# A change to a kernel

A Trainium2 kernel in Tile for eight cores. Each change is traced through the code before it is run; then its result is given, and at the end why.

## The inputs

From the reference program:

~~~python
kernel_name = 'mk_adj_preln_d2_adj_r2_bd4ff5'
~~~

The reference program's inputs, by name, type and shape, before any split over the cores:

~~~text
x: bfloat16 [16, 512, 128]
adj: bfloat16 [512, 512]
L0_gnn_Wg0: bfloat16 [128, 128]
L0_gnn_bg0: bfloat16 [128]
L0_gnn_Wg1: bfloat16 [128, 128]
L0_gnn_bg1: bfloat16 [128]
L0_gnn_Wih: bfloat16 [4, 512, 128]
L0_gnn_Whh: bfloat16 [4, 512, 128]
L0_gnn_bih: bfloat16 [4, 512]
L0_gnn_bhh: bfloat16 [4, 512]
L1_gnn_W1: bfloat16 [256, 128]
L1_gnn_b1: bfloat16 [256]
L1_gnn_g1: bfloat16 [256]
L1_gnn_be1: bfloat16 [256]
L1_gnn_W2: bfloat16 [128, 256]
L1_gnn_b2: bfloat16 [128]
L1_gnn_g2: bfloat16 [128]
L1_gnn_be2: bfloat16 [128]
~~~

## The kernel

This version passes the check below. Parts that the changes do not touch are left out, as marked.

~~~python
import concourse.tile as tile
from concourse import bass, mybir
from concourse.libnrt import PhysicalAddress, get_dma_mask_from_physical, logical_to_physical_core_id
from concourse.masks import make_identity
BF = mybir.dt.bfloat16
F32 = mybir.dt.float32
ACT = mybir.ActivationFunctionType
ALU = mybir.AluOpType
NB = 2
T = 512
D = 128
EPS = 1e-5
GROUPS = [list(range(8))]
SLOT_GATE = [1, 0, 2, 3]
def input_shard_spec() -> dict[str, tuple]:
    return {"x": (("core_a", "core_b", "hbm"), None, None)}
class Plan:
    HOP = {"PE": 0.2, "A": 0.16, "V": 0.12, "G": 0.12, "D": 0.0}
    def __init__(self):
        self.ops = []
        self.banks = {}
    def op(self, eng, fn, *deps, need=None, frees=None, bonus=0.0, rel=0.0):
        o = dict(id=len(self.ops), eng=eng, fn=fn, deps=[], need=need, frees=frees, end=None, bonus=bonus, rel=rel)
        for d in deps:
            o["deps"].extend(d if isinstance(d, list) else [d])
        self.ops.append(o)
        return o
    def load(self, at):
        o = self.op({"D": 0.0}, None)
        o.update(start=at, end=at, on="D")
        return o
    def hop(self, d, on):
        return 0.0 if d["on"] == on else self.HOP[d["on"]]
# ... lines 34 to 48 left out
        order = []
# ... lines 50 to 96 left out
def kernel(tc: tile.TileContext, ins: dict, outs: list) -> None:
    nc = tc.nc
    out = outs[0]
    V, S, G, PE = nc.vector, nc.scalar, nc.gpsimd, nc.tensor
    with tc.sbuf_pool(name="cst", bufs=1) as cst, tc.sbuf_pool(name="wk", bufs=2) as wk, tc.psum_pool(
        name="ps", bufs=1
    ) as pp:
        P = pp.tile([128, 8, 512], F32, name="P")
        PB = P[:].bitcast(BF)
        xt = cst.tile([128, NB, 4, D], BF, name="xt")
        xv = ins["x"][:].rearrange("b (p c) f -> p b c f", c=4)
        adj = cst.tile([128, 4, T], BF, name="adj")
        av = ins["adj"][:].rearrange("(i p) s -> p i s", p=128)
        wg = cst.tile([128, 2, D], BF, name="wg")
        wih = cst.tile([128, 4, 4, D], BF, name="wih")
        whh = cst.tile([128, 3, 4, D], BF, name="whh")
        w1 = cst.tile([128, 2, D], BF, name="w1")
        w2 = cst.tile([128, 256], BF, name="w2")
        bgr = cst.tile([1, D], BF, name="bgr")
        bg1 = cst.tile([128, D], BF, name="bg1")
        bl = cst.tile([128, 4, D], BF, name="bl")
        gb = cst.tile([128, 6], BF, name="gb")
        ident = cst.tile([128, 128], BF, name="ident")
        ones = cst.tile([128, 512], BF, name="ones")
        epst = cst.tile([128, 1], F32, name="epst")
        neghalf = cst.tile([128, 8], F32, name="neghalf")
        scr = cst.tile([128, 4], F32, name="scr")
        oh8 = cst.tile([128, 4], BF, name="oh8")
        onehot = cst.tile([128, 4, 256], BF, name="onehot")
        negones = cst.tile([128, 1], BF, name="negones")
        h0 = cst.tile([128, NB, 4, D], BF, name="h0")
        adjT = cst.tile([128, 4, T], BF, name="adjT")
        rsum = cst.tile([1, T], BF, name="rsum")
        wihT = cst.tile([128, 4, 4, D], BF, name="wihT")
        whhT = cst.tile([128, 3, 4, D], BF, name="whhT")
        w12 = cst.tile([128, 4, D], BF, name="w12")
        dg = cst.tile([128, 4, 128], BF, name="dg")
        dgf = cst.tile([128, 4, 128], BF, name="dgf")
        deg = cst.tile([128, 4], F32, name="deg")
        dinv = cst.tile([128, 4], F32, name="dinv")
        dB = cst.tile([128, T], BF, name="dB")
        ahT = cst.tile([128, 4, T], BF, name="ahT")
        hA = [cst.tile([128, T], BF, name=f"hA{b}") for b in range(NB)]
        hB = [cst.tile([128, T], BF, name=f"hB{b}") for b in range(NB)]
        hD = [cst.tile([128, 128], BF, name=f"hD{b}") for b in range(NB)]
        f = cst.tile([128, NB, 4, D], BF, name="f")
        st1 = cst.tile([128, 2, NB, 6], F32, name="st1")
        zb = cst.tile([128, NB, 2, T], BF, name="zb")
        H = [slice(0, 256), slice(256, 512)]
# ... lines 146 to 163 left out
        G.memset(bl[:], 0.0)
        V.memset(ones[:, 256:512], 1.0)
        nc.sync.dma_start(out=bl[0:4], in_=ins["L0_gnn_bih"][:].rearrange("l (g j) -> g l j", g=4))
        nc.sync.dma_start(out=bl[4:8], in_=ins["L0_gnn_bhh"][:].rearrange("l (g j) -> g l j", g=4))
# ... lines 168 to 175 left out
        nc.sync.dma_start(out=gb[:, 5:6], in_=ins["L1_gnn_be2"][:].unsqueeze(1))
        S.activation(scr[:, 0:1], epst[:], ACT.Sqrt)
        for k in range(12):
            PE.matmul(P[:, 6, 256:512], lhsT=ones[:, 0:128], rhs=ones[:, 0:256], start=True, stop=True)
        G.tensor_tensor(oh8[:], ident[:, 0:4], ident[:, 4:8], ALU.add)
        G.tensor_scalar(oh8[:, 2:3], oh8[:, 2:3], 2.0, None, ALU.mult)
        for s in range(4):
            g = SLOT_GATE[s]
            G.tensor_copy(onehot[:, s, :], oh8[:, g : g + 1].to_broadcast([128, 256]))
        G.memset(negones[:], -1.0)
        pl = Plan()
        BATCH, HALF = 1.0, 0.5
        op = pl.op
        MM = 0.0005
        d_x = [pl.load(2.5), pl.load(3.8)]
        d_adj = [pl.load(3.6), pl.load(4.7)]
        d_wg0, d_wih0, d_wg1, d_bl = pl.load(5.0), pl.load(5.7), pl.load(6.3), pl.load(6.8)
        d_w = {}
        for l in range(1, 4):
            d_w[l] = [pl.load(6.9 + 1.46 * (l - 1) + 0.73), pl.load(6.9 + 1.46 * l)]
        d_w12 = [pl.load(11.6), pl.load(11.8)]
        def copy(e, dst, src, relu=False):
            if e == "A":
                S.activation(dst, src, ACT.Relu if relu else ACT.Copy)
            elif relu:
                V.tensor_scalar(dst, src, 0.0, None, ALU.max)
            else:
                V.tensor_copy(dst, src)
        st = [wk.tile([128, 4, 6], F32, name=f"st{b}") for b in range(NB)]
        mv = [wk.tile([128, 4, 2], F32, name=f"mv{b}") for b in range(NB)]
        sd = [wk.tile([128, 4], F32, name=f"sd{b}") for b in range(NB)]
        r = [wk.tile([128, 4], F32, name=f"r{b}") for b in range(NB)]
        nm = [wk.tile([128, 4], F32, name=f"nm{b}") for b in range(NB)]
        def adjbank(i):
            return PB[:, i // 2, 512 * (i % 2) : 512 * (i % 2) + 512]
        def adj_pe(e, i):
            for c in range(4):
                PE.transpose(adjbank(i)[:, 128 * c : 128 * c + 128], adj[:, i, c::4], ident[:])
        def rsum_pe(e, i):
            sl = slice(128 * i, 128 * i + 128)
            for c in range(4):
                PE.matmul(P[0:1, 2, sl], lhsT=ones[:, 0:1], rhs=adjT[:, c, sl], start=c == 0, stop=c == 3)
        def ln1_norm(e, b, c):
            o, i, nm_, r_ = h0[:, b, c, :], xt[:, b, c, :], nm[b][:, c : c + 1], r[b][:, c : c + 1]
            if e == "A":
                S.activation(o, i, ACT.Relu, bias=nm_, scale=r_)
            elif e == "G":
                G.tensor_scalar(o, i, r_, nm_, ALU.mult, ALU.add)
            else:
                V.tensor_scalar(o, i, mv[b][:, c, 0:1], r_, ALU.subtract, ALU.mult)
        o_adjT = []
        for i in range(4):
            a_ = op({"PE": 0.3}, lambda e, i=i: adj_pe(e, i), d_adj[i // 2])
            o_adjT.append(
                op(
                    {"A": 0.48, "V": 0.34},
                    lambda e, i=i: copy(e, adjT[:, :, 128 * i : 128 * i + 128], adjbank(i).rearrange("p (c t) -> p c t", c=4)),
                    a_,
                )
            )
        o_rs = [op({"PE": 0.28}, lambda e, i=i: rsum_pe(e, i), o_adjT[i]) for i in range(4)]
        o_rsum = op({"A": 0.48}, lambda e: S.activation(rsum[:], P[0:1, 2, :], ACT.Copy), o_rs)
        o_h0 = []
        o_sq = []
        for b in range(NB):
            bo = BATCH * (1 - b)
            ss = [op({"V": 0.202}, lambda e, b=b, c=c: V.bn_stats(st[b][:, c, :], xt[:, b, c, :]), d_x[b], bonus=bo) for c in range(4)]
            aa = [op({"V": 0.075}, lambda e, b=b, c=c: V.bn_aggr(mv[b][:, c, :], st[b][:, c, :]), ss[c], bonus=bo) for c in range(4)]
            q_ = op({"A": 0.19}, lambda e, b=b: S.activation(sd[b][:], mv[b][:, :, 1], ACT.Sqrt, bias=epst[:]), aa, bonus=bo)
            o_sq.append(q_)
            q_ = op({"V": 0.094}, lambda e, b=b: V.reciprocal(r[b][:], sd[b][:]), q_, bonus=bo)
            n_ = op({"V": 0.073}, lambda e, b=b: V.scalar_tensor_tensor(nm[b][:], mv[b][:, :, 0], -1.0, r[b][:], ALU.mult, ALU.mult), q_, bonus=bo)
            nn = [op({"G": 0.421}, lambda e, b=b, c=c: ln1_norm(e, b, c), n_, bonus=bo) for c in (2, 3)]
            nn += [op({"V": 0.223}, lambda e, b=b, c=c: ln1_norm(e, b, c), n_, bonus=bo) for c in (0, 1)]
            o_h0.append(
                [
                    op({"V": 0.135}, lambda e, b=b: V.tensor_scalar(h0[:, b, 0:2], h0[:, b, 0:2], 0.0, None, ALU.max), nn, bonus=bo),
                    op({"V": 0.135}, lambda e, b=b: V.tensor_scalar(h0[:, b, 2:4], h0[:, b, 2:4], 0.0, None, ALU.max), nn, bonus=bo),
                ]
            )
        o_tab = op({"A": 1.38}, lambda e: S.activation(scr[:, 1:2], epst[:], ACT.Sigmoid), o_sq)
        def wtrans(bank, off, src):
            for s in range(4):
                PE.transpose(PB[:, bank, off + 128 * s : off + 128 * s + 128], src[:, SLOT_GATE[s], :], ident[:])
        def dbl(e, ap):
            (V if e == "V" else G).tensor_scalar(ap, ap, 2.0, None, ALU.mult)
        o_wT = {}
        last7 = []
        for l in range(4):
            ev = []
            srcs = [(wih[:, l], wihT[:, l])] if l == 0 else [(wih[:, l], wihT[:, l]), (whh[:, l - 1], whhT[:, l - 1])]
            for k, (s_, d_) in enumerate(srcs):
                ld = d_wih0 if l == 0 else d_w[l][k]
                sc_ = op({"V": 0.102}, lambda e, s_=s_: dbl(e, s_[:, 2, :]), ld, bonus=0 if l < 2 else -5)
                tr_ = op({"PE": 0.28}, lambda e, s_=s_, k=k: wtrans(7, 512 * k, s_), sc_, last7[k : k + 1] if l else [], rel=(0, 0, 18, 25)[l])
                ev.append(
                    op(
                        {"A": 0.48, "V": 0.34},
                        lambda e, d_=d_, k=k: copy(e, d_.rearrange("p s j -> p (s j)"), PB[:, 7, 512 * k : 512 * k + 512]),
                        tr_,
                    )
                )
            o_wT[l] = ev
            last7 = ev if l else ev + ev
        def w12_pe(e):
            for i in range(2):
                PE.transpose(PB[:, 7, 128 * i : 128 * i + 128], w1[:, i, :], ident[:])
                PE.transpose(PB[:, 7, 256 + 128 * i : 384 + 128 * i], w2[:, 128 * i : 128 * i + 128], ident[:])
        w_ = op({"PE": 0.28}, w12_pe, d_w12, last7, rel=29)
        o_w12 = op({"V": 0.34}, lambda e: V.tensor_copy(w12[:].rearrange("p i f -> p (i f)"), PB[:, 7, 0:512]), w_)
        ag = [wk.tile([128, T], BF, name=f"ag{b}") for b in range(NB)]
        h1 = [wk.tile([128, T], BF, name=f"h1{b}") for b in range(NB)]
        m1 = [wk.tile([128, 4, D], BF, name=f"m1{b}") for b in range(NB)]
        WB = [5, 2]
        def g_agg(lhs, b, k):
            for c in range(4):
                PE.matmul(P[:, 3 + b, H[k]], lhsT=lhs[:, c, :], rhs=adjT[:, c, H[k]], start=c == 0, stop=c == 3)
        def g_b0(e, b):
            PE.matmul(P[:, WB[b], :], lhsT=bgr[:], rhs=rsum[:], start=True, stop=False, skip_group_check=True)
        def g_w0(e, b, k):
            PE.matmul(P[:, WB[b], H[k]], lhsT=wg[:, 0, :], rhs=ag[b][:, H[k]], start=False, stop=True, skip_group_check=True)
        def g_m1(e, b):
            for c in range(4):
                PE.matmul(P[:, b, 128 * c : 128 * c + 128], lhsT=h1[b][:, c::4], rhs=wg[:, 1, :], start=True, stop=True)
        def m1_evac(b, k):
            o_, i_ = m1[b][:, 2 * k : 2 * k + 2, :], P[:, b, H[k]].rearrange("p (c f) -> p c f", c=2)
            V.tensor_tensor(o_, i_, bg1[:].unsqueeze(1).to_broadcast([128, 2, D]), ALU.add)
        EV = {"A": 0.27, "V": 0.335}
        o_hA = [[None, None] for _ in range(NB)]
        o_m1ev = []
        for b in range(NB):
            agv = []
            bo = BATCH * (1 - b)
            for k in range(2):
                a_ = op({"PE": 0.45}, lambda e, b=b, k=k: g_agg(h0[:, b], b, k), o_h0[b], o_adjT[2 * k : 2 * k + 2], bonus=bo)
                agv.append(op(EV, lambda e, b=b, k=k: copy(e, ag[b][:, H[k]], P[:, 3 + b, H[k]]), a_, bonus=bo))
            b_ = op({"PE": 0.25}, lambda e, b=b: g_b0(e, b), o_rsum, d_wih0, bonus=bo)
            h1v = []
            for k in range(2):
                a_ = op({"PE": 0.13}, lambda e, b=b, k=k: g_w0(e, b, k), b_, agv[k], d_wg0, bonus=bo)
                h1v.append(op(EV, lambda e, b=b, k=k: copy(e, h1[b][:, H[k]], P[:, WB[b], H[k]], True), a_, bonus=bo))
            a_ = op({"PE": 0.25}, lambda e, b=b: g_m1(e, b), o_adjT, h1v, d_wg1, bonus=bo)
            mve = [op({"V": 0.335}, lambda e, b=b, k=k: m1_evac(b, k), a_, bonus=bo) for k in range(2)]
            o_m1ev.append(mve)
            for k in range(2):
                a_ = op({"PE": 0.45}, lambda e, b=b, k=k: g_agg(m1[b], b, k), mve, agv, bonus=bo)
                o_hA[b][k] = op(EV, lambda e, b=b, k=k: copy(e, hA[b][:, H[k]], P[:, 3 + b, H[k]], True), a_, bonus=bo)
        def deg_pe(e, c):
            o_ = P[:, 6, c : c + 1]
            for k in range(4):
                PE.matmul(o_, lhsT=adjT[:, k, c::4], rhs=ones[:, 0:1], start=k == 0, stop=False, skip_group_check=True)
            for k in range(4):
                PE.matmul(o_, lhsT=adj[:, k, c::4], rhs=ones[:, 0:1], start=False, stop=False, skip_group_check=True)
            PE.matmul(o_, lhsT=dg[:, c, :], rhs=negones[:], start=False, stop=True, skip_group_check=True)
        def dB_pe(e):
            for c in range(4):
                PE.matmul(P[:, 6, c::4], lhsT=ones[:, 0:128], rhs=dgf[:, c, :], start=True, stop=True, skip_group_check=True)
        dd = []
        prev = []
        for c in range(4):
            a_ = op({"G": 0.383}, lambda e, c=c: G.tensor_tensor(dg[:, c, :], adjT[:, c, c::4], ident[:], ALU.mult), o_adjT)
            prev = [op({"PE": 0.4}, lambda e, c=c: deg_pe(e, c), a_, prev, rel=8 + 5 * c)]
            dd += prev
        a_ = op({"V": 0.08}, lambda e: V.tensor_scalar(deg[:], P[:, 6, 0:4], 1.0, None, ALU.add), dd)
        o_dinv = op({"G": 0.99}, lambda e: G.tensor_tensor(dinv[:], deg[:], neghalf[:, 0:4], ALU.pow), a_)
        dgs = [op({"G": 0.421}, lambda e, c=c: G.tensor_scalar(dgf[:, c, :], ident[:], dinv[:, c : c + 1], None, ALU.mult), o_dinv) for c in range(4)]
        a_ = o_dBpe = op({"PE": 0.28}, dB_pe, dgs)
        o_dB = op({"A": 0.48, "V": 0.6}, lambda e: copy(e, dB[:], P[:, 6, :]), a_)
        o_ah = []
        for c in range(4):
            a_ = op({"V": 0.335}, lambda e, c=c: V.tensor_tensor(ahT[:, c, :], adjT[:, c, :], dB[:], ALU.mult), o_dB, bonus=-3)
            o_ah.append(op({"G": 0.383}, lambda e, c=c: G.tensor_tensor(ahT[:, c, c::4], ahT[:, c, c::4], dgf[:, c, :], ALU.add), a_))
        P6 = P[:, 0:6, :].rearrange("p k n -> p (k n)")
        STREAMS = [(0, 0), (0, 1), (1, 0), (1, 1)]
        def i_bias(it):
            l, N, W, s0 = it["l"], it["N"], it["W"], it["s0"]
            it["pv"] = P6[:, 512 * it["bank"] : 512 * it["bank"] + 4 * W].rearrange("p (s n) -> p s n", s=4)
            per = min(4, 512 // W)
            for a in range(4 // per):
                lo, hi = max(a * per, s0), (a + 1) * per
                PE.matmul(it["pv"][:, lo:hi, 0:N], lhsT=bl[:, l, :], rhs=onehot[:, lo:hi, 0:N], start=True, stop=False, skip_group_check=True)
        def i_x(it):
            for s in range(it["s0"], 4):
                PE.matmul(
                    it["pv"][:, s, 0 : it["N"]], lhsT=wihT[:, it["l"], s, :], rhs=it["x"], start=False, stop=it["first"], skip_group_check=True
                )
        def i_h(it):
            for s in range(4):
                PE.matmul(
                    it["pv"][:, s, 0 : it["N"]], lhsT=whhT[:, it["l"] - 1, s, :], rhs=it["prev"]["h"], start=False, stop=True, skip_group_check=True
                )
        def i_sig(it):
            N, s0 = it["N"], it["s0"]
            it["t"] = wk.tile([128, 4, it["W"]], BF, name="t" + it["nm"])
            S.activation(it["t"][:, s0:4, 0:N], it["pv"][:, s0:4, 0:N], ACT.Sigmoid)
        def i_u(it):
            N, t = it["N"], it["t"]
            it["u"] = wk.tile([128, it["W"]], BF, name=("C" if it["first"] else "u") + it["nm"])
            V.scalar_tensor_tensor(it["u"][:, 0:N], t[:, 2, 0:N], 0.5, t[:, 1, 0:N], ALU.subtract, ALU.mult)
            if it["first"]:
                it["C"] = it["u"]
        def i_v(e, it):
            N = it["N"]
            it["v"] = wk.tile([128, it["W"]], BF, name="v" + it["nm"])
            (G if e == "G" else V).tensor_tensor(it["v"][:, 0:N], it["t"][:, 0, 0:N], it["prev"]["C"][:, 0:N], ALU.mult)
        def i_c(it):
            N = it["N"]
            it["C"] = wk.tile([128, it["W"]], BF, name="C" + it["nm"])
            V.tensor_tensor(it["C"][:, 0:N], it["v"][:, 0:N], it["u"][:, 0:N], ALU.add)
        def i_tanh(it):
            N = it["N"]
            it["k"] = wk.tile([128, it["W"]], BF, name="k" + it["nm"])
            S.activation(it["k"][:, 0:N], it["C"][:, 0:N], ACT.Tanh, scale=2.0)
        def i_out(it):
            N = it["N"]
            if it["ho"] is None:
                it["h"] = wk.tile([128, it["W"]], BF, name="h" + it["nm"])[:, 0:N]
            else:
                it["h"] = it["ho"]
            V.tensor_tensor(it["h"], it["t"][:, 3, 0:N], it["k"][:, 0:N], ALU.mult)
# ... lines 396 to 439 left out
        st2n = cst.tile([128, NB, 4, 6], F32, name="st2n")
        mv2n = cst.tile([128, NB, 4, 2], F32, name="mv2n")
        r2 = cst.tile([128, NB, 4], F32, name="r2")
        nb2 = cst.tile([128, NB, 4], F32, name="nb2")
        sd3 = cst.tile([128, NB], F32, name="sd3")
        def x2_bank(e, b):
            PE.matmul(P[:, 6 + b, :], lhsT=ident[:], rhs=xt[:, b], start=True, stop=False, skip_group_check=True)
        def x2_pe(e, b, c):
            src = hB[b][:, c::4] if c < 3 else hD[b][:]
            PE.matmul(P[:, 6 + b, 128 * c : 128 * c + 128], lhsT=src, rhs=ident[:], start=False, stop=True, skip_group_check=True)
        def ln2_stats(e, b, c):
            V.bn_stats(st2n[:, b, c, :], P[:, 6 + b, 128 * c : 128 * c + 128])
            V.bn_aggr(mv2n[:, b, c, :], st2n[:, b, c, :])
        def ln2_pow(e, b, c0, c1):
            G.tensor_scalar(r2[:, b, c0:c1], mv2n[:, b, c0:c1, 1], EPS, None, ALU.add)
            G.tensor_tensor(r2[:, b, c0:c1], r2[:, b, c0:c1], neghalf[:, 0 : c1 - c0], ALU.pow)
        def ln2_coef(e, b, c0, c1):
            V.tensor_tensor(r2[:, b, c0:c1], r2[:, b, c0:c1], dinv[:, c0:c1], ALU.mult)
            V.scalar_tensor_tensor(nb2[:, b, c0:c1], mv2n[:, b, c0:c1, 0], -1.0, r2[:, b, c0:c1], ALU.mult, ALU.mult)
        def ln2_last(e):
            V.reciprocal(r2[:, :, 3], sd3[:])
            V.tensor_scalar(r2[:, :, 3], r2[:, :, 3], dinv[:, 3:4], None, ALU.mult)
            V.scalar_tensor_tensor(nb2[:, :, 3], mv2n[:, :, 3, 0], -1.0, r2[:, :, 3], ALU.mult, ALU.mult)
        def ln2_f(e, b, c):
            src = P[:, 6 + b, 128 * c : 128 * c + 128]
            if e == "A":
                S.activation(f[:, b, c, :], src, ACT.Relu, bias=nb2[:, b, c : c + 1], scale=r2[:, b, c : c + 1])
            else:
                V.tensor_scalar(f[:, b, c, :], src, r2[:, b, c : c + 1], nb2[:, b, c : c + 1], ALU.mult, ALU.add)
                V.tensor_scalar(f[:, b, c, :], f[:, b, c, :], 0.0, None, ALU.max)
        def l1_agg(e, b, c):
            PE.matmul(P[:, b, :], lhsT=f[:, b, c, :], rhs=ahT[:, c, :], start=c == 0, stop=c == 3)
        acc = cst.tile([128, 3], F32, name="acc")
        sqj = cst.tile([128, T], BF, name="sqj")
        ag2 = [wk.tile([128, T], BF, name=f"ag{b}") for b in range(NB)]
        o_st, o_zb, s3, fss = [], [], [], []
        o_tab2 = op({"A": 1.38}, lambda e: S.activation(scr[:, 2:3], epst[:], ACT.Sqrt), tanhs, bonus=3)
        l3 = [ends[3, hf, b] for hf in range(2) for b in range(NB)]
        for b in range(NB):
            p3 = [ends[2, hf, b] for hf in range(2)]
            x_ = op({"PE": 0.27}, lambda e, b=b: x2_bank(e, b), o_w12, o_dB)
            fs = []
            ss = []
            for c in range(3):
                a_ = op({"PE": 0.07}, lambda e, b=b, c=c: x2_pe(e, b, c), x_, p3)
                ss.append(op({"V": 0.28}, lambda e, b=b, c=c: ln2_stats(e, b, c), a_, bonus=-2.5))
            a_ = op({"G": 1.0}, lambda e, b=b: ln2_pow(e, b, 0, 3), ss)
            a_ = op({"V": 0.15}, lambda e, b=b: ln2_coef(e, b, 0, 3), a_, o_dinv)
            for c in range(3):
                fs.append(op({"A": 0.35} if c else {"V": 0.47}, lambda e, b=b, c=c: ln2_f(e, b, c), a_, bonus=-4))
            a_ = op({"PE": 0.07}, lambda e, b=b: x2_pe(e, b, 3), x_, [ends[3, hf, b] for hf in range(2)], bonus=4)
            s3.append(op({"V": 0.28}, lambda e, b=b: ln2_stats(e, b, 3), a_, bonus=4))
            fss.append(fs)
        a_ = op({"A": 0.19}, lambda e: S.activation(sd3[:], mv2n[:, :, 3, 1], ACT.Sqrt, bias=epst[:]), s3, o_tab2, bonus=4)
        o_l2 = op({"V": 0.24}, ln2_last, a_, o_dinv, bonus=4)
        for b in range(NB):
            fs = fss[b]
            fs.append(op({"A": 0.35} if b == 0 else {"V": 0.47}, lambda e, b=b: ln2_f(e, b, 3), o_l2, bonus=4))
            prev = []
            for c in range(4):
                prev = [op({"PE": 0.26}, lambda e, b=b, c=c: l1_agg(e, b, c), fs[c], o_ah, prev, l3)]
            ae = [op(EV, lambda e, b=b, k=k: copy(e, ag2[b][:, H[k]], P[:, b, H[k]]), prev) for k in range(2)]
            for i in range(2):
                bk = 2 + 2 * b + i
                a_ = op(
                    {"PE": 0.26},
                    lambda e, b=b, i=i, bk=bk: PE.matmul(P[:, bk, :], lhsT=w12[:, i, :], rhs=ag2[b][:], start=True, stop=True),
                    ae,
                    o_w12,
                )
                if (b, i) != (0, 1):
                    o_st.append(op({"V": 0.6}, lambda e, b=b, i=i, bk=bk: V.bn_stats(st1[:, i, b, :], P[:, bk, :]), a_, bonus=1 - b))
                    o_zb.append(
                        op({"A": 0.48}, lambda e, b=b, i=i, bk=bk: S.activation(zb[:, b, i, :], P[:, bk, :], ACT.Copy), a_, bonus=-3)
                    )
                    continue
                rec = st1[:, i, b, :].rearrange("p (u k) -> p u k", k=3)
                a_ = op({"A": 0.58}, lambda e, b=b, i=i, bk=bk: S.activation(zb[:, b, i, :], P[:, bk, :], ACT.Copy, accum_out=acc[:, 0:1]), a_)
                o_zb.append(a_)
                a_ = op({"V": 0.08}, lambda e: V.tensor_scalar(acc[:, 1:2], acc[:, 0:1], -1.0 / T, None, ALU.mult), a_, bonus=3)
                q_ = op(
                    {"A": 0.67},
                    lambda e, bk=bk: S.activation(sqj[:], P[:, bk, :], ACT.Square, bias=acc[:, 1:2], accum_out=acc[:, 2:3]),
                    a_,
                    bonus=3,
                )
                o_st.append(op({"G": 0.2}, lambda e, rec=rec: G.memset(rec[:, :, 0], T / 2.0), o_ah))
                o_st.append(op({"V": 0.08}, lambda e, rec=rec: V.tensor_scalar(rec[:, :, 1], acc[:, 1:2].to_broadcast([128, 2]), -1.0, None, ALU.mult), a_))
                o_st.append(op({"V": 0.08}, lambda e, rec=rec: V.tensor_scalar(rec[:, :, 2], acc[:, 2:3].to_broadcast([128, 2]), 0.5, None, ALU.mult), q_))
        g0 = o_hA
        order = pl.run(
            {
                0: o_m1ev[0],
                1: o_m1ev[1],
                2: o_m1ev[1],
                3: o_hA[0],
                4: o_hA[1],
                5: o_m1ev[0],
            }
        )
        pe_end, filling = 3.7, True
        last_sig = max(o["end"] for o in order if o["frees"] is not None)
        z_pe = [o for o in order if o["on"] == "PE"][-1]
        for o in order:
            if o["on"] == "PE" and filling:
                for k in range(int((o["start"] - pe_end - 0.15) / 0.15)):
                    PE.matmul(P[:, 6, 256:512], lhsT=ones[:, 0:128], rhs=ones[:, 0:256], start=True, stop=True)
                pe_end = o["end"]
                filling = o is not o_dBpe
            elif o["on"] == "PE" and last_sig - 3.5 < o["start"]:
                for k in range(int((o["start"] - pe_end - 0.1) / 0.15)):
                    PE.matmul(P[:, 5, 0:256], lhsT=ones[:, 0:128], rhs=ones[:, 0:256], start=True, stop=True)
                pe_end = o["end"]
            elif o["on"] == "PE":
                pe_end = o["end"]
            o["fn"](o["on"])
        for k in range(8):
            PE.matmul(P[:, 0, :], lhsT=ones[:, 0:128], rhs=ones[:], start=True, stop=True)
        ms.__exit__(None, None, None)
        def exchange(mine, n, nm):
            every = cst.tile([128, 8, n], F32, name="every" + nm)
            with tc.collective(replica_groups=GROUPS, shared_outs=[every[:]], sems=1) as cc:
                (recv,) = cc.sems
                inc = cc.remote_dma_broadcast_einops(every[:], mine, remote_sem=recv, repeat="R p f -> S p R f")
                cc.wait_inc(recv, inc, acquire=[every[:]])
            return every
        ev1 = exchange(st1[:].rearrange("p i b k -> p (i b k)"), 24, "1")
        g2f = cst.tile([128, 1], F32, name="g2f")
        G.tensor_copy(g2f[:], gb[:, 4:5])
        bf = cst.tile([128, 2], F32, name="bf")
        st2 = cst.tile([128, NB, 6], F32, name="st2")
        oT = cst.tile([128, NB, T], BF, name="oT")
        nm0 = cst.tile([128, 3], F32, name="nm0")
        mv1 = cst.tile([128, 2, 2], F32, name="mv1")
        c1 = cst.tile([128, 8], F32, name="c1")
        hh = [cst.tile([128, 2, T], BF, name=f"hh{b}") for b in range(NB)]
        with tc.manual_schedule():
            for i in range(2):
                V.bn_aggr(mv1[:, i, :], ev1[:, :, 12 * i : 12 * i + 12])
            sd1, r1, sc1, mg, sh = (c1[:, 0:2], c1[:, 2:4], c1[:, 4:6], c1[:, 6:8], cst.tile([128, 2], F32, name="sh")[:])
# ... lines 580 to 585 left out
            V.tensor_tensor(sh, r1, mg, ALU.mult)
            V.tensor_tensor(sh[:, 0:1], sh[:, 0:1], bf[:, 0:1], ALU.add)
            V.tensor_tensor(sh[:, 1:2], sh[:, 1:2], gb[:, 3:4], ALU.add)
            V.tensor_scalar(hh[0][:, 0, :], zb[:, 0, 0, :], sc1[:, 0:1], sh[:, 0:1], ALU.mult, ALU.max)
            S.activation(hh[0][:, 1, :], zb[:, 0, 1, :], ACT.Relu, bias=sh[:, 1:2], scale=sc1[:, 1:2])
            V.tensor_scalar(hh[1][:, 0, :], zb[:, 1, 0, :], sc1[:, 0:1], sh[:, 0:1], ALU.mult, ALU.max)
            V.tensor_scalar(hh[1][:, 1, :], zb[:, 1, 1, :], sc1[:, 1:2], sh[:, 1:2], ALU.mult, ALU.add)
            V.tensor_scalar(hh[1][:, 1, :], hh[1][:, 1, :], 0.0, None, ALU.max)
            for b, i in ((0, 0), (0, 1), (1, 0), (1, 1)):
                PE.matmul(P[:, b, :], lhsT=w12[:, 2 + i, :], rhs=hh[b][:, i, :], start=i == 0, stop=i == 1)
            for b in range(NB):
                V.bn_stats(st2[:, b, :], P[:, b, :])
            V.bn_aggr(nm0[:, 0:2], st2[:, 0, :])
            V.tensor_scalar(nm0[:, 2:3], nm0[:, 0:1], -1.0, None, ALU.mult)
            for b in range(NB):
                S.activation(oT[:, b, :], P[:, b, :], ACT.Identity, bias=nm0[:, 2:3])
            for k in range(7):
                PE.matmul(P[:, 2, :], lhsT=ones[:, 0:128], rhs=hh[1][:, 1, :], start=True, stop=True)
        ev2 = exchange(st2[:].rearrange("p b k -> p (b k)"), 12, "2")
        ds = cst.tile([128, 2, 128], BF, name="ds")
        y = cst.tile([128, NB, 4, D], BF, name="y")
        mv2 = cst.tile([128, 2], F32, name="mv2")
        c2 = cst.tile([128, 4], F32, name="c2")
        with tc.manual_schedule():
            V.bn_aggr(mv2[:], ev2[:])
            S.activation(c2[:, 0:1], mv2[:, 1:2], ACT.Sqrt, bias=epst[:])
            V.tensor_tensor(c2[:, 2:3], nm0[:, 0:1], mv2[:, 0:1], ALU.subtract)
            V.tensor_tensor(c2[:, 2:3], c2[:, 2:3], gb[:, 4:5], ALU.mult)
            V.reciprocal(c2[:, 1:2], c2[:, 0:1])
            V.tensor_scalar(ds[:, 0, :], ident[:], c2[:, 1:2], g2f[:], ALU.mult, ALU.mult)
            V.scalar_tensor_tensor(c2[:, 3:4], c2[:, 2:3], c2[:, 1:2], gb[:, 5:6], ALU.mult, ALU.add)
            V.tensor_scalar(ds[:, 1, :], ident[:], c2[:, 3:4], None, ALU.mult)
            for b in range(NB):
                for c in range(4):
                    PE.matmul(P[:, 6 + b, 128 * c : 128 * c + 128], lhsT=oT[:, b, c::4], rhs=ds[:, 0, :], start=False, stop=False, skip_group_check=True)
            for b in range(NB):
                PE.matmul(
                    P[:, 6 + b, :].rearrange("p (c f) -> p c f", c=4),
                    lhsT=ones[:, 0:128],
                    rhs=ds[:, 1, :].unsqueeze(1).to_broadcast([128, 4, 128]),
                    start=False,
                    stop=True,
                    skip_group_check=True,
                )
                yv = y[:, b].rearrange("p c f -> p (c f)")
                V.tensor_copy(yv[:, H[0]], P[:, 6 + b, H[0]])
                S.activation(yv[:, H[1]], P[:, 6 + b, H[1]], ACT.Copy)
        yall = cst.tile([128, 8, NB, 4 * D], BF, name="yall")
        ov = out[:].rearrange("(r b) (p c) f -> p r b (c f)", r=8, c=4)
        pieces = [(b, slice(64 * k, 64 * k + 64)) for b in range(NB) for k in range(2)]
# ... lines 636 to 664 left out
~~~

## The check

Each version is built for the chip and then run in the instruction-level simulator with its race detector on. The run must end, and the outputs must be finite and agree with the reference within bounds. A version can fail by a data race, a semaphore race, a deadlock, NaN or inf, wrong values, a read of memory that it has not written, or a refusal by the build. The simulator fills memory that was never written with NaN and refuses most reads of bytes that still belong to an earlier tile. Tile gives a tile its slot at its first write; tiles of one tag take their slots in the order in which the code first writes them, while other ready work may be reordered; a deadlock over slots is found when the kernel is built.

## Change 1, to the kernel above

~~~diff
--- before.py
+++ after.py
@@ -207,14 +207,14 @@
         r = [wk.tile([128, 4], F32, name=f"r{b}") for b in range(NB)]
         nm = [wk.tile([128, 4], F32, name=f"nm{b}") for b in range(NB)]
         def adjbank(i):
-            return PB[:, i // 2, 512 * (i % 2) : 512 * (i % 2) + 512]
+            return PB[:, i, 0:512]
         def adj_pe(e, i):
             for c in range(4):
                 PE.transpose(adjbank(i)[:, 128 * c : 128 * c + 128], adj[:, i, c::4], ident[:])
         def rsum_pe(e, i):
             sl = slice(128 * i, 128 * i + 128)
             for c in range(4):
-                PE.matmul(P[0:1, 2, sl], lhsT=ones[:, 0:1], rhs=adjT[:, c, sl], start=c == 0, stop=c == 3)
+                PE.matmul(P[0:1, 4, sl], lhsT=ones[:, 0:1], rhs=adjT[:, c, sl], start=c == 0, stop=c == 3)
         def ln1_norm(e, b, c):
             o, i, nm_, r_ = h0[:, b, c, :], xt[:, b, c, :], nm[b][:, c : c + 1], r[b][:, c : c + 1]
             if e == "A":
@@ -234,7 +234,7 @@
                 )
             )
         o_rs = [op({"PE": 0.28}, lambda e, i=i: rsum_pe(e, i), o_adjT[i]) for i in range(4)]
-        o_rsum = op({"A": 0.48}, lambda e: S.activation(rsum[:], P[0:1, 2, :], ACT.Copy), o_rs)
+        o_rsum = op({"A": 0.48}, lambda e: S.activation(rsum[:], P[0:1, 4, :], ACT.Copy), o_rs)
         o_h0 = []
         o_sq = []
         for b in range(NB):
@@ -267,11 +267,11 @@
             for k, (s_, d_) in enumerate(srcs):
                 ld = d_wih0 if l == 0 else d_w[l][k]
                 sc_ = op({"V": 0.102}, lambda e, s_=s_: dbl(e, s_[:, 2, :]), ld, bonus=0 if l < 2 else -5)
-                tr_ = op({"PE": 0.28}, lambda e, s_=s_, k=k: wtrans(7, 512 * k, s_), sc_, last7[k : k + 1] if l else [], rel=(0, 0, 18, 25)[l])
+                tr_ = op({"PE": 0.28}, lambda e, s_=s_, k=k: wtrans(7 - k, 0, s_), sc_, last7[k : k + 1] if l else [], rel=(0, 0, 18, 25)[l])
                 ev.append(
                     op(
                         {"A": 0.48, "V": 0.34},
-                        lambda e, d_=d_, k=k: copy(e, d_.rearrange("p s j -> p (s j)"), PB[:, 7, 512 * k : 512 * k + 512]),
+                        lambda e, d_=d_, k=k: copy(e, d_.rearrange("p s j -> p (s j)"), PB[:, 7 - k, 0:512]),
                         tr_,
                     )
                 )
@@ -286,14 +286,13 @@
         ag = [wk.tile([128, T], BF, name=f"ag{b}") for b in range(NB)]
         h1 = [wk.tile([128, T], BF, name=f"h1{b}") for b in range(NB)]
         m1 = [wk.tile([128, 4, D], BF, name=f"m1{b}") for b in range(NB)]
-        WB = [5, 2]
-        def g_agg(lhs, b, k):
+        def g_agg(lhs, bank, k):
             for c in range(4):
-                PE.matmul(P[:, 3 + b, H[k]], lhsT=lhs[:, c, :], rhs=adjT[:, c, H[k]], start=c == 0, stop=c == 3)
+                PE.matmul(P[:, bank, H[k]], lhsT=lhs[:, c, :], rhs=adjT[:, c, H[k]], start=c == 0, stop=c == 3)
         def g_b0(e, b):
-            PE.matmul(P[:, WB[b], :], lhsT=bgr[:], rhs=rsum[:], start=True, stop=False, skip_group_check=True)
+            PE.matmul(P[:, 4 + b, :], lhsT=bgr[:], rhs=rsum[:], start=True, stop=False, skip_group_check=True)
         def g_w0(e, b, k):
-            PE.matmul(P[:, WB[b], H[k]], lhsT=wg[:, 0, :], rhs=ag[b][:, H[k]], start=False, stop=True, skip_group_check=True)
+            PE.matmul(P[:, 4 + b, H[k]], lhsT=wg[:, 0, :], rhs=ag[b][:, H[k]], start=False, stop=True, skip_group_check=True)
         def g_m1(e, b):
             for c in range(4):
                 PE.matmul(P[:, b, 128 * c : 128 * c + 128], lhsT=h1[b][:, c::4], rhs=wg[:, 1, :], start=True, stop=True)
@@ -302,24 +301,27 @@
             V.tensor_tensor(o_, i_, bg1[:].unsqueeze(1).to_broadcast([128, 2, D]), ALU.add)
         EV = {"A": 0.27, "V": 0.335}
         o_hA = [[None, None] for _ in range(NB)]
-        o_m1ev = []
+        o_m1ev, o_agv, o_h1 = [], [], []
         for b in range(NB):
             agv = []
             bo = BATCH * (1 - b)
             for k in range(2):
-                a_ = op({"PE": 0.45}, lambda e, b=b, k=k: g_agg(h0[:, b], b, k), o_h0[b], o_adjT[2 * k : 2 * k + 2], bonus=bo)
-                agv.append(op(EV, lambda e, b=b, k=k: copy(e, ag[b][:, H[k]], P[:, 3 + b, H[k]]), a_, bonus=bo))
-            b_ = op({"PE": 0.25}, lambda e, b=b: g_b0(e, b), o_rsum, d_wih0, bonus=bo)
-            h1v = []
-            for k in range(2):
-                a_ = op({"PE": 0.13}, lambda e, b=b, k=k: g_w0(e, b, k), b_, agv[k], d_wg0, bonus=bo)
-                h1v.append(op(EV, lambda e, b=b, k=k: copy(e, h1[b][:, H[k]], P[:, WB[b], H[k]], True), a_, bonus=bo))
-            a_ = op({"PE": 0.25}, lambda e, b=b: g_m1(e, b), o_adjT, h1v, d_wg1, bonus=bo)
+                a_ = op({"PE": 0.53}, lambda e, b=b, k=k: g_agg(h0[:, b], 2 * b + k, k), o_h0[b], o_adjT[2 * k : 2 * k + 2], o_adjT[2 * b + k], bonus=bo)
+                agv.append(op(EV, lambda e, b=b, k=k: copy(e, ag[b][:, H[k]], P[:, 2 * b + k, H[k]]), a_, bonus=bo))
+            o_agv.append(agv)
+            b_ = op({"PE": 0.27}, lambda e, b=b: g_b0(e, b), o_rsum, d_wih0, bonus=bo)
+            a_ = [op({"PE": 0.15}, lambda e, b=b, k=k: g_w0(e, b, k), b_, agv[k], d_wg0, bonus=bo) for k in range(2)]
+            h1v = op({"A": 0.48, "V": 0.6}, lambda e, b=b: copy(e, h1[b][:], P[:, 4 + b, :], True), a_, bonus=bo)
+            o_h1.append(h1v)
+            a_ = op({"PE": 0.27}, lambda e, b=b: g_m1(e, b), o_agv[0], h1v, d_wg1, bonus=bo)
             mve = [op({"V": 0.335}, lambda e, b=b, k=k: m1_evac(b, k), a_, bonus=bo) for k in range(2)]
             o_m1ev.append(mve)
+        for b in range(NB):
+            bo = BATCH * (1 - b)
             for k in range(2):
-                a_ = op({"PE": 0.45}, lambda e, b=b, k=k: g_agg(m1[b], b, k), mve, agv, bonus=bo)
-                o_hA[b][k] = op(EV, lambda e, b=b, k=k: copy(e, hA[b][:, H[k]], P[:, 3 + b, H[k]], True), a_, bonus=bo)
+                bk = 2 + 2 * b + k
+                a_ = op({"PE": 0.53}, lambda e, b=b, k=k, bk=bk: g_agg(m1[b], bk, k), o_m1ev[b], o_agv[1] if b == 0 else o_h1, bonus=bo)
+                o_hA[b][k] = op(EV, lambda e, b=b, k=k, bk=bk: copy(e, hA[b][:, H[k]], P[:, bk, H[k]], True), a_, bonus=bo)
         def deg_pe(e, c):
             o_ = P[:, 6, c : c + 1]
             for k in range(4):
@@ -468,11 +470,12 @@
                 V.tensor_scalar(f[:, b, c, :], src, r2[:, b, c : c + 1], nb2[:, b, c : c + 1], ALU.mult, ALU.add)
                 V.tensor_scalar(f[:, b, c, :], f[:, b, c, :], 0.0, None, ALU.max)
         def l1_agg(e, b, c):
-            PE.matmul(P[:, b, :], lhsT=f[:, b, c, :], rhs=ahT[:, c, :], start=c == 0, stop=c == 3)
+            for k in range(2):
+                PE.matmul(P[:, 2 * b + k, H[k]], lhsT=f[:, b, c, :], rhs=ahT[:, c, H[k]], start=c == 0, stop=c == 3, skip_group_check=True)
         acc = cst.tile([128, 3], F32, name="acc")
         sqj = cst.tile([128, T], BF, name="sqj")
         ag2 = [wk.tile([128, T], BF, name=f"ag{b}") for b in range(NB)]
-        o_st, o_zb, s3, fss = [], [], [], []
+        o_st, o_zb, s3, fss, ag2e = [], [], [], [], []
         o_tab2 = op({"A": 1.38}, lambda e: S.activation(scr[:, 2:3], epst[:], ACT.Sqrt), tanhs, bonus=3)
         l3 = [ends[3, hf, b] for hf in range(2) for b in range(NB)]
         for b in range(NB):
@@ -486,7 +489,7 @@
             a_ = op({"G": 1.0}, lambda e, b=b: ln2_pow(e, b, 0, 3), ss)
             a_ = op({"V": 0.15}, lambda e, b=b: ln2_coef(e, b, 0, 3), a_, o_dinv)
             for c in range(3):
-                fs.append(op({"A": 0.35} if c else {"V": 0.47}, lambda e, b=b, c=c: ln2_f(e, b, c), a_, bonus=-4))
+                fs.append(op({"A": 0.35} if b == 0 else {"V": 0.47}, lambda e, b=b, c=c: ln2_f(e, b, c), a_, bonus=-4))
             a_ = op({"PE": 0.07}, lambda e, b=b: x2_pe(e, b, 3), x_, [ends[3, hf, b] for hf in range(2)], bonus=4)
             s3.append(op({"V": 0.28}, lambda e, b=b: ln2_stats(e, b, 3), a_, bonus=4))
             fss.append(fs)
@@ -498,25 +501,27 @@
             prev = []
             for c in range(4):
                 prev = [op({"PE": 0.26}, lambda e, b=b, c=c: l1_agg(e, b, c), fs[c], o_ah, prev, l3)]
-            ae = [op(EV, lambda e, b=b, k=k: copy(e, ag2[b][:, H[k]], P[:, b, H[k]]), prev) for k in range(2)]
+            ae = [op(EV, lambda e, b=b, k=k: copy(e, ag2[b][:, H[k]], P[:, 2 * b + k, H[k]]), prev) for k in range(2)]
+            ag2e.append(ae)
             for i in range(2):
-                bk = 2 + 2 * b + i
+                bk = 4 + i if b == 0 else i
                 a_ = op(
                     {"PE": 0.26},
                     lambda e, b=b, i=i, bk=bk: PE.matmul(P[:, bk, :], lhsT=w12[:, i, :], rhs=ag2[b][:], start=True, stop=True),
                     ae,
+                    ag2e[0],
                     o_w12,
                 )
                 if (b, i) != (0, 1):
                     o_st.append(op({"V": 0.6}, lambda e, b=b, i=i, bk=bk: V.bn_stats(st1[:, i, b, :], P[:, bk, :]), a_, bonus=1 - b))
                     o_zb.append(
-                        op({"A": 0.48}, lambda e, b=b, i=i, bk=bk: S.activation(zb[:, b, i, :], P[:, bk, :], ACT.Copy), a_, bonus=-3)
+                        op({"A": 0.48}, lambda e, b=b, i=i, bk=bk: S.activation(zb[:, b, i, :], P[:, bk, :], ACT.Copy), o_st[-1], bonus=-3)
                     )
                     continue
                 rec = st1[:, i, b, :].rearrange("p (u k) -> p u k", k=3)
                 a_ = op({"A": 0.58}, lambda e, b=b, i=i, bk=bk: S.activation(zb[:, b, i, :], P[:, bk, :], ACT.Copy, accum_out=acc[:, 0:1]), a_)
                 o_zb.append(a_)
-                a_ = op({"V": 0.08}, lambda e: V.tensor_scalar(acc[:, 1:2], acc[:, 0:1], -1.0 / T, None, ALU.mult), a_, bonus=3)
+                a_ = op({"G": 0.18}, lambda e: G.tensor_scalar(acc[:, 1:2], acc[:, 0:1], -1.0 / T, None, ALU.mult), a_, bonus=3)
                 q_ = op(
                     {"A": 0.67},
                     lambda e, bk=bk: S.activation(sqj[:], P[:, bk, :], ACT.Square, bias=acc[:, 1:2], accum_out=acc[:, 2:3]),
@@ -524,17 +529,17 @@
                     bonus=3,
                 )
                 o_st.append(op({"G": 0.2}, lambda e, rec=rec: G.memset(rec[:, :, 0], T / 2.0), o_ah))
-                o_st.append(op({"V": 0.08}, lambda e, rec=rec: V.tensor_scalar(rec[:, :, 1], acc[:, 1:2].to_broadcast([128, 2]), -1.0, None, ALU.mult), a_))
-                o_st.append(op({"V": 0.08}, lambda e, rec=rec: V.tensor_scalar(rec[:, :, 2], acc[:, 2:3].to_broadcast([128, 2]), 0.5, None, ALU.mult), q_))
+                o_st.append(op({"G": 0.18}, lambda e, rec=rec: G.tensor_scalar(rec[:, :, 1], acc[:, 1:2].to_broadcast([128, 2]), -1.0, None, ALU.mult), a_))
+                o_st.append(op({"G": 0.18}, lambda e, rec=rec: G.tensor_scalar(rec[:, :, 2], acc[:, 2:3].to_broadcast([128, 2]), 0.5, None, ALU.mult), q_))
         g0 = o_hA
         order = pl.run(
             {
                 0: o_m1ev[0],
                 1: o_m1ev[1],
-                2: o_m1ev[1],
-                3: o_hA[0],
-                4: o_hA[1],
-                5: o_m1ev[0],
+                2: [o_hA[0][0]],
+                3: [o_hA[0][1]],
+                4: [o_hA[1][0]],
+                5: [o_hA[1][1]],
             }
         )
         pe_end, filling = 3.7, True
@@ -554,7 +559,7 @@
                 pe_end = o["end"]
             o["fn"](o["on"])
         for k in range(8):
-            PE.matmul(P[:, 0, :], lhsT=ones[:, 0:128], rhs=ones[:], start=True, stop=True)
+            PE.matmul(P[:, 2, :], lhsT=ones[:, 0:128], rhs=ones[:], start=True, stop=True)
         ms.__exit__(None, None, None)
         def exchange(mine, n, nm):
             every = cst.tile([128, 8, n], F32, name="every" + nm)
@@ -592,15 +597,15 @@
             V.tensor_scalar(hh[1][:, 1, :], zb[:, 1, 1, :], sc1[:, 1:2], sh[:, 1:2], ALU.mult, ALU.add)
             V.tensor_scalar(hh[1][:, 1, :], hh[1][:, 1, :], 0.0, None, ALU.max)
             for b, i in ((0, 0), (0, 1), (1, 0), (1, 1)):
-                PE.matmul(P[:, b, :], lhsT=w12[:, 2 + i, :], rhs=hh[b][:, i, :], start=i == 0, stop=i == 1)
+                PE.matmul(P[:, 2 + b, :], lhsT=w12[:, 2 + i, :], rhs=hh[b][:, i, :], start=i == 0, stop=i == 1)
             for b in range(NB):
-                V.bn_stats(st2[:, b, :], P[:, b, :])
+                V.bn_stats(st2[:, b, :], P[:, 2 + b, :])
             V.bn_aggr(nm0[:, 0:2], st2[:, 0, :])
             V.tensor_scalar(nm0[:, 2:3], nm0[:, 0:1], -1.0, None, ALU.mult)
             for b in range(NB):
-                S.activation(oT[:, b, :], P[:, b, :], ACT.Identity, bias=nm0[:, 2:3])
+                S.activation(oT[:, b, :], P[:, 2 + b, :], ACT.Identity, bias=nm0[:, 2:3])
             for k in range(7):
-                PE.matmul(P[:, 2, :], lhsT=ones[:, 0:128], rhs=hh[1][:, 1, :], start=True, stop=True)
+                PE.matmul(P[:, 5, :], lhsT=ones[:, 0:128], rhs=hh[1][:, 1, :], start=True, stop=True)
         ev2 = exchange(st2[:].rearrange("p b k -> p (b k)"), 12, "2")
         ds = cst.tile([128, 2, 128], BF, name="ds")
         y = cst.tile([128, NB, 4, D], BF, name="y")
@@ -628,8 +633,7 @@
                     skip_group_check=True,
                 )
                 yv = y[:, b].rearrange("p c f -> p (c f)")
-                V.tensor_copy(yv[:, H[0]], P[:, 6 + b, H[0]])
-                S.activation(yv[:, H[1]], P[:, 6 + b, H[1]], ACT.Copy)
+                copy("AV"[b], yv, P[:, 6 + b, :])
         yall = cst.tile([128, 8, NB, 4 * D], BF, name="yall")
         ov = out[:].rearrange("(r b) (p c) f -> p r b (c f)", r=8, c=4)
         pieces = [(b, slice(64 * k, 64 * k + 64)) for b in range(NB) for k in range(2)]
~~~

### Trace

1. The diff, in order:
   - `adjbank`: the adj transposes move to banks 0..3, columns 0:512 bf16. `rsum` moves from bank 2 to bank 4.
   - `wtrans(7 - k, 0, s_)`: wih transposes stay in bank 7, whh (k=1) transposes go to bank 6, bf16 0:512.
   - `g_agg` takes a bank: h0 aggregation in banks 2b+k, m1 aggregation in 2+2b+k. `g_b0`/`g_w0` use 4+b. h1 gets one evacuation.
   - `l1_agg` is split over banks 2b+k. z goes to banks 4, 5 (b=0) and 0, 1 (b=1).
   - acc arithmetic moves to GpSimd, zb copies follow `bn_stats`, and the stream frees are remapped.
   - Tail: fillers in banks 2 and 5, second matmul in banks 2, 3, y evacuated in one copy per b.

2. adj, rsum and h0 aggregation. Does `g_agg(h0[:, b], 2 * b + k, k)` overwrite a transpose not yet evacuated? b=0: bank 0 waits on o_adjT[0:2], bank 1 on o_adjT[2:4] plus `o_adjT[2 * b + k]` = o_adjT[1]. b=1: bank 2 adds o_adjT[2], bank 3 has o_adjT[3]. All four closed. `g_b0` on bank 4 waits on `o_rsum`, the reader of row 0 there. Bank 5 has no earlier printed use.

3. m1. `g_m1` for b=0,1 writes banks 0,1, last read by b=0's ag copies: `o_agv[0]` is a dependency. m1 aggregation b=0 in banks 2,3 waits on `o_agv[1]`; b=1 in banks 4,5 waits on `o_h1`, complete since the second loop runs after both appends. The free map names the last reader of each bank: m1 evacuations for 0,1, one hA copy each for 2..5. These hold.

4. Bank 6. Its users before the tail now are `deg_pe` (fp32 columns 0..3), `dB_pe` (all), warm-up fillers (columns 256:512), x2 for b=0, and the whh transposes. `PB[:, 6, 0:512]` in bf16 is fp32 columns 0..255, so it covers deg columns 0..3. Does a dependency keep the two apart? The transpose has `sc_, last7[k : k + 1]`, only the load, the doubling and the previous evacuation. `deg_pe` has `a_, prev`: the dg product and the preceding deg. Neither names the other. `Plan.run` is partly left out; the printed `op` carries only explicit deps, and no bank number is given for these ops.

5. By hand. The deg ops are chained, `rel=8 + 5 * c`: 8, 13, 18, 23. The sole reader is `V.tensor_scalar(deg[:], P[:, 6, 0:4], ...)` after all four, `dd`. The whh transposes: l=1 loads at 6.9+1.46 = 8.36, rel 0; l=2 has rel 18; l=3 has rel 25. Reading `rel` as an earliest time, as the numbers suggest:
   - c=0: about 8, column 0 written.
   - l=1 k=1: about 8.5 or later, columns 0..255 overwritten, column 0 lost.
   - c=1 at 13 writes column 1.
   - l=2 k=1 at about 18 overwrites columns 0 and 1, perhaps 2.
   - c=3 at 23, then the read of columns 0..3.

   To escape, no whh transpose may fall between c=0 and the read, yet c=3 cannot start before 23 and l=2 weights are released at 18 for the layer-2 work.

6. Does a semaphore repair this? Tile derives waits from the emitted order of accesses to `P`; it makes the transpose write follow the deg write, and the deg read follow the transpose. So no race is left, only stale intent: the read returns two bf16 weights as one fp32 word. The Trainium skill's PSUM page states that a PE transpose of 2-byte elements never accumulates and overwrites, whatever its flag, so the partial degree is not preserved.

7. Size of the damage. Column 0 holds slot 0's transposed weights, so deg becomes roughly 1 + a weight, in place of a sum of adj rows and columns plus 1. `dinv` takes power -0.5. It stays finite unless a weight is below -1, whose scale is not printed. dinv scales `r2`, `dgf`, `dB` and `ahT`; columns of different c are wrong by different amounts, so the normalisations downstream do not cancel it.

8. Bank 5 fillers. In the late phase, `PE.matmul(P[:, 5, 0:256], ...)` is emitted before a PE op whenever the planned gap allows. Formerly bank 5 held z for (1,1). Now it holds z for (0,1), read by the Copy with accum_out and then, after a GpSimd step, by Square: about 0.58+0.18+0.67 plus hops. The z matmuls for b=1 likely follow z(0,1), and they wait for evacuations of 0.27 or more. Can a filler land before Square? Nothing in the printed loop prevents it; `bk = 4 + i` puts z in the very bank the filler clears. It would replace half the row with 128.0, again finite. This one depends on the planned gaps.

9. L1. `l1_agg` writes banks 0..3 after `l3`; start flags fall at c==0 per bank, so each group owns its bank. z b=1 in banks 0,1 waits on `ag2e[0]`, the readers of those banks. z b=0 in 4,5 follows l3 through `prev`. Closed.

10. GpSimd operands `acc`, `rec` are SBUF F32, so no PSUM rule is met. The zb copy after `o_st[-1]` refers to the just-appended bn_stats, defined.

11. x2 for b=0 on bank 6 waits on `o_dB` and on `o_w12`, whose transpose waits on `last7`, both last evacuations. No clobber there. `dB_pe` against the l=3 whh transpose (rel 25) has no edge either, so dB itself may be overwritten before its copy.

12. Tail: banks 2,3 for the second matmul, filler in bank 5 with z already copied to zb, and one copy per b of `P[:, 6 + b, :]` to a [128, 512] bf16 view. Each is legal and ordered after its writers.

13. Weighing: the bank 6 collision is met on every plausible order, with the degree columns overwritten by whh transposes before the only read. The bank 5 filler is possible besides. Both are ordered by semaphores and finite, so the forecast is outputs that differ from the reference; NaN would need a weight below -1.

Verdict before the run: it gives wrong values (chance of passing: 5 in 100).

### Result

The version produced NaN or inf.

~~~text
concourse.bass_interp.WorkerFailure: Worker process crashed during simulation: 1 (exit code 1), 2 (exit code 1), 3 (exit code 1), 4 (exit code 1), 5 (exit code 1), 6 (exit code 1), 7 (exit code 1), 8 (exit code 1)
Worker 1 raised bass_rust.NonfiniteError: dinv_132 has 2 nan elements, 1.5625%
(The other workers' errors are in this exception's `raised`, and on stderr.)
~~~

## Trying a fix

Steps 4 to 7 found it: `wtrans(7 - k, 0, s_)` overwrites degree columns in bank 6. `dinv_132` with 2 nan elements, 1.5625%, fits a negative corrupted `deg` raised to -0.5. The whh transposes return to bank 7's upper half; step 8's bank 5 hazard is mended too.

~~~diff
--- before.py
+++ after.py
@@ -268,9 +268,9 @@
                 ld = d_wih0 if l == 0 else d_w[l][k]
                 sc_ = op({"V": 0.102}, lambda e, s_=s_: dbl(e, s_[:, 2, :]), ld, bonus=0 if l < 2 else -5)
-                tr_ = op({"PE": 0.28}, lambda e, s_=s_, k=k: wtrans(7 - k, 0, s_), sc_, last7[k : k + 1] if l else [], rel=(0, 0, 18, 25)[l])
+                tr_ = op({"PE": 0.28}, lambda e, s_=s_, k=k: wtrans(7, 512 * k, s_), sc_, last7[k : k + 1] if l else [], rel=(0, 0, 18, 25)[l])
                 ev.append(
                     op(
                         {"A": 0.48, "V": 0.34},
-                        lambda e, d_=d_, k=k: copy(e, d_.rearrange("p s j -> p (s j)"), PB[:, 7 - k, 0:512]),
+                        lambda e, d_=d_, k=k: copy(e, d_.rearrange("p s j -> p (s j)"), PB[:, 7, 512 * k : 512 * k + 512]),
                         tr_,
                     )
@@ -505,5 +505,5 @@
             ag2e.append(ae)
             for i in range(2):
-                bk = 4 + i if b == 0 else i
+                bk = (4, 1)[i] if b == 0 else (0, 5)[i]
                 a_ = op(
                     {"PE": 0.26},
~~~

Bank 6 again holds only fillers, degrees, dB and x2, so no transpose reaches `deg` or `dB`. With z(0,1) in bank 1 and z(1,1) in bank 5, a late filler no longer falls between z(0,1) and its Square. The remaining risk is the left-out bank allocation: the new free map may place a live stream in bank 5 while late fillers write there, which would give wrong values. Chance of passing: 77 in 100.

The patched version passed the check.

The pass confirms that returning the whh transposes to bank 7's upper half removes the NaN; the patched version was not run on a chip. It cures the fault and gives up the change's separate whh bank and the z(0,1) and z(1,1) placement. The try's list for bank 6 is short by one user: the tail adds the output sums there too, in `P[:, 6 + b, ...]` for b=0, long after `deg` and `dB` have been read. No run tested the bank 5 hunk alone, so that hazard is not proven. The forecast's worry about a live stream in bank 5 was a guess at left-out lines.

## Why change 1 failed

The deciding rule is the Trainium skill's, from its PSUM page: a PE transpose of 2-byte elements overwrites and never accumulates. Before the change both transposes lay in bank 7, so no Plan dependency between the whh transposes and `deg_pe` was needed. Which column and weight gave the NaN is not shown.

On a chip the sums would be lost likewise: ordered instructions overwrite live data. No chip run was made.

The trace in hindsight. Steps 4 to 6 reached the collision. The wrong verdict came from step 13. Step 7 had rightly said "It stays finite unless a weight is below -1, whose scale is not printed", but step 13 called both hazards finite and ranked wrong values first. That assumed small weights without support: the body of `setup_float32` is not printed, so neither finite wrong values nor NaN could be derived for certain. The printed `ALU.pow` did show that `dinv` needs a positive degree, which 1 plus a weight need not be; that deserved more weight for NaN at `dinv`, before any output is compared.

Step 7 also described the true degree loosely: `deg_pe` subtracts the diagonal through `negones`.

Step 8's filler on bank 5 was a possibility that depended on planned gaps, and no run shows that it did harm. Step 11's `dB_pe` hazard was a sound finding, and returning the transposes to bank 7 removes it.

To carry over. When transposes move to another PSUM bank, convert their bf16 columns to fp32 columns and look for any data still live there that no planner dependency keeps apart from them. If the overwritten value feeds a power of -0.5, weigh NaN as seriously as wrong finite values.
